# A change to a kernel

A Trainium2 kernel in raw Bass. Each change is traced through the code before it is run; then its result is given, and at the end why.

## The inputs

From the reference program:

~~~python
kernel_name = 'mk_vit_tower_d4_tok_img1024_r4_225faa'
~~~

The reference program's inputs, by name, type and shape:

~~~text
x: float32 [32, 3, 96, 96]
L0_tok_weight: float32 [256, 768]
L0_tok_class_token: float32 [1, 1, 256]
L0_tok_pos_embedding: float32 [1, 1, 256]
L0_attn_Wq: float32 [256, 256]
L0_attn_Wk: float32 [256, 256]
L0_attn_Wv: float32 [256, 256]
L0_attn_u: float32 [16, 16]
L0_attn_v: float32 [16, 16]
L0_attn_Wo: float32 [256, 256]
L0_attn_bo: float32 [256]
L0_ffn_w1: float32 [1024, 256]
L0_ffn_conv_w: float32 [1024, 1, 3]
L0_ffn_conv_b: float32 [1024]
L0_ffn_w2: float32 [256, 1024]
L1_attn_W1: float32 [256, 256]
L1_attn_b1: float32 [256]
L1_attn_W2: float32 [16, 256]
L1_attn_b2: float32 [16]
L1_attn_W3: float32 [16, 256]
L1_attn_b3: float32 [16]
L1_attn_A: float32 [256, 16]
L1_ffn_W1: float32 [4, 256, 1024]
L1_ffn_b1: float32 [4, 1024]
L1_ffn_W2: float32 [4, 1024, 256]
L1_ffn_b2: float32 [4, 256]
L1_ffn_Wu: float32 [256, 1]
L1_ffn_bu: float32 [1]
L2_attn_W_in: float32 [256, 1024]
L2_attn_conv_w: float32 [4, 1, 512]
L2_attn_conv_b: float32 [512]
L2_attn_W_x: float32 [512, 96]
L2_attn_W_dt: float32 [64, 512]
L2_attn_b_dt: float32 [512]
L2_attn_A_log: float32 [512, 16]
L2_attn_D: float32 [512]
L2_attn_W_out: float32 [512, 256]
L2_ffn_router_w: float32 [256, 16]
L2_ffn_gate_w: float32 [16, 256, 256]
L2_ffn_up_w: float32 [16, 256, 256]
L2_ffn_down_w: float32 [16, 256, 256]
L3_attn_w_ln1: float32 [256]
L3_attn_w_ln2: float32 [256]
L3_attn_W_qkvz: float32 [256, 3072]
L3_attn_W_ba: float32 [256, 16]
L3_attn_conv_w: float32 [2048, 4]
L3_attn_dt_bias: float32 [8]
L3_attn_A_log: float32 [8]
L3_attn_gate_norm_w: float32 [128]
L3_attn_W_out: float32 [1024, 256]
L3_attn_W_router: float32 [256, 8]
L3_attn_W_gate_e: float32 [8, 256, 128]
L3_attn_W_up_e: float32 [8, 256, 128]
L3_attn_W_down_e: float32 [8, 128, 256]
L3_ffn_w_ln1: float32 [256]
L3_ffn_Wq: float32 [256, 1024]
L3_ffn_Wkva: float32 [256, 64]
L3_ffn_Wkvb: float32 [32, 512]
L3_ffn_Wo: float32 [1024, 256]
L3_ffn_w_ln2: float32 [256]
L3_ffn_Wgate: float32 [256, 8]
L3_ffn_expert_bias: float32 [8]
L3_ffn_Wg: float32 [8, 256, 128]
L3_ffn_Wu: float32 [8, 256, 128]
L3_ffn_Wd: float32 [8, 128, 256]
L3_ffn_sWg: float32 [1, 256, 128]
L3_ffn_sWu: float32 [1, 256, 128]
L3_ffn_sWd: float32 [1, 128, 256]
~~~

## The kernel

This version passes the check below. Parts that the changes do not touch are left out, as marked.

~~~python
import math
from contextlib import ExitStack
import concourse.bass as bass
import numpy as np
from concourse import mybir
ALU = mybir.AluOpType
ACT = mybir.ActivationFunctionType
F32 = mybir.dt.float32
F32R = mybir.dt.float32r
BF16 = mybir.dt.bfloat16
U32 = mybir.dt.uint32
X = mybir.AxisListType.X
P = 128
B, S, D = 32, 37, 256
G = 3
TT = G * S
NT = 11
T = NT * TT
KC = D // P
NCH = 3
CH = T // NCH
BANK = 512
ROWS = [(0, 96), (96, TT)]
ROUND = 12582912.0
def sems(nc, stack, names):
    made = {n: nc.alloc_semaphore(n) for n in names.split()}
    for sem in made.values():
        nc.gpsimd.nop().then_inc(sem, 1)
    nc.all_engine_barrier()
    stack.callback(lambda: nc.clear_and_free_semaphores(list(made.values())))
    return made
def bufs(nc, stack):
    def sb(name, shape, dt=F32):
        return stack.enter_context(nc.sbuf_tensor(name, shape, dt))
    def ps(name, shape, dt=F32):
        return stack.enter_context(nc.psum_tensor(name, shape, dt))
    return sb, ps
def chain(eng, sem, at=0):
    n = [0]
    def link(ins):
        n[0] += 1
        ins.then_inc(sem, 1)
        eng.wait_ge(sem, at + n[0] + 1)
    link.count = lambda: n[0]
    return link
def flat2(ap):
    return ap.rearrange("p a d -> p (a d)")
def span(i, n):
    return slice(i * n, (i + 1) * n) if isinstance(i, int) else bass.ds(i * n if n > 1 else i, n)
def norm_transpose(nc, name, h, xT, ident, eps, center, w_dram=None, w_plus=0.0, x_tok=None, turn=True,
                   loads=(), ahead=()):
    with ExitStack() as stack:
        sb, ps = bufs(nc, stack)
        s = sems(nc, stack, " ".join(f"{name}_{x}" for x in (
# ... lines 55 to 57 left out
        xn = x_tok if x_tok is not None else sb(f"{name}_xn", [TT, NT, D])
        stats = sb(f"{name}_stats", [TT, NT, 6])
        mv = sb(f"{name}_mv", [TT, NT, 2])
        var = sb(f"{name}_var", [TT, NT])
        half = sb(f"{name}_half", [TT, NT])
        rstd = sb(f"{name}_rstd", [TT, NT])
        shift = sb(f"{name}_shift", [TT, NT])
        w = sb(f"{name}_w", [P, KC])
        pt = ps(f"{name}_pt", [P, KC * NCH, BANK])
        groups = [(0, 4), (4, 8), (8, NT)] if turn else []
        halves = [(0, 6), (6, NT)]
        ACT_TILES = (2, 5, 9)
        block = stack.enter_context(nc.Block())
        @block.sync
        def _(sp):
            if w_dram is not None:
                sp.dma_start(w[:, :], w_dram).then_inc(s["w_loaded"], 16)
            for dst, src in loads:
                sp.dma_start(dst, src).then_inc(s["loaded"], 16)
            for dst, src, landed in ahead:
                sp.dma_start(dst, src).then_inc(landed, 16)
            if loads:
                sp.wait_ge(s["loaded"], 16 * len(loads) + 1)
        @block.vector
        def _(dve):
            link = chain(dve, s["v"])
            nc.vector.memset(half[:, :], -0.5)
            for a, b in halves:
# ... lines 86 to 91 left out
                mean, v = (flat2(mv[:, a:b, k:k + 1]) for k in range(2))
                if center:
                    ins = nc.vector.tensor_scalar(var[:, a:b], v, 1.0, eps, ALU.mult, ALU.add)
                else:
                    link(nc.vector.tensor_tensor(shift[:, a:b], mean, mean, ALU.mult))
                    ins = nc.vector.scalar_tensor_tensor(var[:, a:b], v, eps, shift[:, a:b], ALU.add, ALU.add)
                ins.then_inc(s["var_ready"], 1)
            if w_dram is not None:
                dve.wait_ge(s["w_loaded"], 17)
                nc.vector.tensor_scalar(w[:, :], w[:, :], w_plus, None, ALU.add).then_inc(s["w_ready"], 1)
                dve.wait_ge(s["w_ready"], 2)
            for n, (a, b) in enumerate(halves):
# ... lines 104 to 107 left out
                for t in range(a, b):
                    if t in ACT_TILES:
                        continue
                    if center:
                        ins = nc.vector.tensor_scalar(xn[:, t, :], h[:, t, :], mv[:, t, 0:1], rstd[:, t:t + 1],
                                                      ALU.subtract, ALU.mult)
                    else:
                        ins = nc.vector.tensor_scalar(xn[:, t, :], h[:, t, :], rstd[:, t:t + 1], None, ALU.mult)
                    ins.then_inc(s["x_dve"], 1)
            for g, (a, b) in enumerate(groups):
                dve.wait_ge(s["turned"], KC * g + 2)
# ... lines 119 to 122 left out
        def _(pool):
            for n, (a, b) in enumerate(halves):
                pool.wait_ge(s["var_ready"], n + 2)
                nc.gpsimd.tensor_tensor(rstd[:, a:b], var[:, a:b], half[:, a:b], ALU.pow).then_inc(s["rstd_ready"], 1)
        @block.tensor
        def _(pe):
            for g, (a, b) in enumerate(groups):
                for k in range(KC):
                    for t in range(a, b):
                        if k == 0:
                            before = sum(x < t for x in ACT_TILES)
                            if t in ACT_TILES:
                                pe.wait_ge(s["x_act"], before + 2)
                            else:
                                pe.wait_ge(s["x_dve"], t - before + 2)
                        last = nc.tensor.transpose(pt[:, k * NCH + g, (t - a) * TT:(t - a + 1) * TT],
                                                   xn[:, t, k * P:(k + 1) * P], ident[0:TT, 0:TT])
                    last.then_inc(s["turned"], 1)
        @block.scalar
        def _(act):
            for t in ACT_TILES:
# ... lines 144 to 147 left out
                if center:
                    ins = nc.scalar.activation(xn[:, t, :], h[:, t, :], ACT.Identity, scale=rstd[:, t:t + 1],
                                               bias=shift[:, t:t + 1])
                else:
                    ins = nc.scalar.activation(xn[:, t, :], h[:, t, :], ACT.Copy, scale=rstd[:, t:t + 1])
                ins.then_inc(s["x_act"], 1)
            if w_dram is not None:
                act.wait_ge(s["w_ready"], 2)
            for g, (a, b) in enumerate(groups):
                act.wait_ge(s["turned"], KC * g + 3)
                nc.scalar.activation(xT[:, 1, a * TT:b * TT], pt[:, NCH + g, 0:(b - a) * TT], ACT.Copy,
                                     scale=w[:, 1:2] if w_dram is not None else 1.0).then_inc(s["done"], 1)
def stage_tok(nc, d, h, ident):
    DIN = 768
    NK = DIN // P
    with ExitStack() as stack:
        sb, ps = bufs(nc, stack)
        parts = [(0, 4), (4, 8), (8, NT)]
        s = sems(nc, stack, "tok_w_in tok_add_in tok_v tok_wsum tok_wtot tok_wq_ready tok_ss tok_ms tok_r "
# ... lines 167 to 177 left out
        add = sb("tok_addend", [TT, NT, D])
# ... lines 179 to 182 left out
        half = sb("tok_halfb", [TT, NT])
# ... lines 184 to 190 left out
        pt = [ps(f"tok_pt{u}", [P, 1024], BF16) for u in range(2)]
        po = [ps(f"tok_po{u}", [P, BANK]) for u in range(2)]
        block = stack.enter_context(nc.Block())
        @block.sync
        def _(sp):
            sp.dma_start(w[:, :, :], d["tok_w"]).then_inc(s["tok_w_in"], 16)
            for g, (a, b) in enumerate(parts):
                for lo, hi in ROWS:
                    sp.dma_start(x[lo:hi, a:b, :], d["patches"][lo:hi, a:b, :]).then_inc(s[f"tok_x{g}"], 16)
            for lo, hi in ROWS:
                sp.dma_start(add[lo:hi, :, :], d["tok_addend"][lo:hi]).then_inc(s["tok_add_in"], 16)
                sp.dma_start(pos[lo:hi, :], d["tok_pos"][lo:hi]).then_inc(s["tok_add_in"], 16)
# ... lines 203 to 226 left out
        def _(pool):
            pool.wait_ge(s["tok_half"], 2)
            for g, (a, b) in enumerate(parts):
                pool.wait_ge(s["tok_ms"], g + 2)
                nc.gpsimd.tensor_tensor(r[:, a:b], ms[:, a:b], half[:, a:b], ALU.pow).then_inc(s["tok_r"], 1)
                if g == 0:
                    pool.wait_ge(s["tok_add_in"], 65)
                for t in range(a, b):
                    nc.gpsimd.tensor_tensor(h[:, t, :], add[:, t, :], pos[:, :], ALU.add).then_inc(s["tok_base"], 1)
# ... lines 236 to 324 left out
def stage_attn0(nc, d, h, xT, ident):
    H, HG = 16, 8
    QG = 4
    NB = H // QG
    W = QG * S
    PG = (H + G - 1) // G
    with ExitStack() as stack:
        sb, ps = bufs(nc, stack)
# ... lines 333 to 345 left out
        s = sems(nc, stack, "a_zero a_qk_mm a_qk_done a_sw_mm a_sw_done a_qpad "
# ... lines 347 to 361 left out
        sm = sb("a_sm", [TT, H])
# ... lines 363 to 369 left out
        block = stack.enter_context(nc.Block())
        @block.tensor
        def _(pe):
# ... lines 373 to 406 left out
            def values(i):
                pe.wait_ge(s["a_xrep"], i + 2)
                pe.wait_ge(s["a_vexp"], i + 1)
                for q in range(G):
                    for k in range(KC):
                        last = nc.tensor.matmul(psV[0:TT, q // 2, (q % 2) * D:(q % 2 + 1) * D],
                                                xrep[:, k, q, :, :].rearrange("p a j -> p (a j)"), wv[:, k, :],
                                                start=(k == 0), stop=(k == KC - 1))
                last.then_inc(s["a_v_mm"], 1)
# ... lines 416 to 453 left out
        def _(act):
# ... lines 455 to 460 left out
            with act.Fori(0, NT) as i:
                act.wait_ge(s["a_max"], i + 2)
                act.wait_ge(s["a_turned"], i + 1)
                nc.scalar.activation(e[:, :, :], m1[:, :, :, :].rearrange("p b h j -> p (b h) j"), ACT.Exp,
                                     scale=0.25).then_inc(s["a_exp"], 1)
# ... lines 466 to 468 left out
                nc.scalar.activation(pT[:, 4, :], psT[0:TT, 1, 0:TT], ACT.Copy).then_inc(s["a_v2"], 1)
                nc.scalar.activation(pT[0:S, 5, :], psT[0:S, 1, TT:2 * TT], ACT.Copy).then_inc(s["a_v2"], 1)
# ... lines 471 to 475 left out
                nc.scalar.activation(oT[0:16, 5, :], psT[0:16, 1, TT:2 * TT], ACT.Copy).then_inc(s["a_oT"], 1)
        @block.gpsimd
        def _(pool):
# ... lines 479 to 483 left out
            with pool.Fori(0, NT) as i:
                pool.wait_ge(s["a_scores"], i + 1)
                for c in range(KC):
                    src = kT[:, c, bass.ds(i * TT, TT)].rearrange("p (q j) -> p q j", q=G)
# ... lines 488 to 500 left out
        def _(dve):
            dve.wait_ge(s["a_zero"], 2)
            n = 0
            for w in range(2):
                for c in range(KC):
                    for t in range(NCH):
                        dve.wait_ge(s["a_qk_mm"], n + 2)
                        src = psS[:, n % 4, 0:CH]
# ... lines 509 to 518 left out
            def rotate(i):
# ... lines 520 to 531 left out
                for m in range(2):
                    ins = nc.vector.tensor_tensor(r[m][:, :, :], r[m][:, :, :], rt[m][:, :, :], ALU.add)
                ins.then_inc(s["a_rot"], 1)
            def softmax(i):
# ... lines 536 to 552 left out
                nc.vector.tensor_tensor(sc, sc, mx[:, :].unsqueeze(2).broadcast_to([TT, H, S]),
                                        ALU.subtract).then_inc(s["a_max"], 1)
# ... lines 555 to 560 left out
            def values(i):
                dve.wait_ge(s["a_v_mm"], i + 2)
                dve.wait_ge(s["a_pv"], i + 1)
                for q in range(G):
                    last = nc.vector.tensor_tensor(vexp[:, q, :], psV[0:TT, q // 2, (q % 2) * D:(q % 2 + 1) * D],
                                                   vmask[:, :], ALU.mult)
                last.then_inc(s["a_vexp"], 1)
# ... lines 568 to 621 left out
def stage_ffn0(nc, d, h, xT, ident):
# ... lines 623 to 625 left out
    with ExitStack() as stack:
        sb, ps = bufs(nc, stack)
# ... lines 628 to 634 left out
        s = sems(nc, stack, "f_v f_v2 f_v3 f_ones f_wsum f_wtot f_wq f_xq f_turned f_qT f_diag f_bc_mm f_bc "
# ... lines 636 to 650 left out
        bc = sb("f_bcb", [P, T])
# ... lines 652 to 657 left out
        pt = ps("f_pt", [P, 4, 2 * BANK], BF16)
# ... lines 659 to 663 left out
        block = stack.enter_context(nc.Block())
        @block.scalar
        def _(act):
# ... lines 667 to 678 left out
            def first_tap(c, u):
                act.wait_ge(s["f_hp"], 3 * c + 4)
                act.wait_ge(s["f_silu"], c)
                nc.scalar.activation(acc[u][:, :, :], hp[u][:, :, 0:S], ACT.Identity, scale=flat2(cw[:, span(c, 1), 0:1]),
                                     bias=cb[:, span(c, 1)]).then_inc(s["f_conv1"], 1)
# ... lines 684 to 688 left out
            nc.scalar.activation(acc[0][:, :, :], hp[0][:, :, 0:S], ACT.Identity, scale=cw[:, 0, 0:1],
                                 bias=cb[:, 0:1]).then_inc(s["f_conv1"], 1)
# ... lines 691 to 746 left out
        def _(pool):
            for u in range(2):
                nc.gpsimd.memset(hp[u][:, :, :], 0.0).then_inc(s["f_edge"], 1)
            for g, (a, b) in enumerate(groups):
                pool.wait_ge(s["f_bc2"], g + 2)
                nc.gpsimd.tensor_tensor(act1[:, 0:MP, a * TT:b * TT], act1[:, 0:MP, a * TT:b * TT],
                                        bc[:, a * TT:b * TT].unsqueeze(1).broadcast_to([P, MP, (b - a) * TT]), ALU.mult
                                        ).then_inc(s["f_scaled"], 1)
        @block.vector
        def _(dve):
            link = chain(dve, s["f_v"])
            nc.vector.memset(ones[:, :], 1.0).then_inc(s["f_ones"], 1)
            link(nc.vector.tensor_copy(identb[:, :], ident[:, :]))
            link(nc.vector.tensor_reduce(mx[:, :], x[:, :, :], X, ALU.max, apply_absolute_value=True))
# ... lines 761 to 770 left out
            for n, (w, wq) in enumerate(((w1, w1q), (w2, w2q))):
                link(nc.vector.tensor_scalar(w[:, :], w[:, :], wscale[:, n:n + 1], None, ALU.mult))
                link(nc.vector.tensor_scalar(w[:, :], w[:, :], ROUND, -ROUND, ALU.add, ALU.add))
                link(nc.vector.tensor_scalar(flat2(wq[:, :, :]), w[:, :], 1.0, -1.0, ALU.min, ALU.max))
# ... lines 775 to 780 left out
            for g, (a, b) in enumerate(groups):
                last = nc.vector.tensor_copy(bc[:, a * TT:b * TT], pm[:, g, 0:(b - a) * TT])
# ... lines 783 to 786 left out
            def widened(c, u):
                if u is not None:
                    dve.wait_ge(s["f_conv3"], c)
                for t in range(NCH):
                    dve.wait_ge(s["f_h_mm"], 3 * c + t + 2)
                    nc.vector.tensor_tensor(hp[u or 0][:, t * NB:(t + 1) * NB, 1:S + 1],
                                            pm[:, t, 0:CH].rearrange("p (b j) -> p b j", j=S),
                                            bc[:, t * CH:(t + 1) * CH].rearrange("p (b j) -> p b j", j=S),
                                            ALU.mult).then_inc(s["f_hp"], 1)
            def taps(c, u):
                dve.wait_ge(s["f_conv1"], c + 2)
                dve.wait_ge(s["f_hp"], 3 * c + 4)
                tap = [flat2(cw[:, span(c, 1), n:n + 1]) for n in range(3)]
# ... lines 800 to 803 left out
            def largest(c):
                dve.wait_ge(s["f_silu"], c + 2)
                dve.wait_ge(s["f_amax"], c + 1)
                one = flat2(act1[:, span(c, 1), :])
                link2(nc.vector.scalar_tensor_tensor(amax[:, :], one, -1.0, amax[:, :], ALU.mult, ALU.max))
                nc.vector.tensor_tensor(amax[:, :], one, amax[:, :], ALU.max).then_inc(s["f_amax"], 1)
            link2 = chain(dve, s["f_v2"])
# ... lines 811 to 813 left out
            with dve.Fori(1, FC // 2) as i:
                link2 = chain(dve, s["f_v2"], 4 * (i - 1) + 1)
# ... lines 816 to 819 left out
            link2 = chain(dve, s["f_v2"], 4 * (FC // 2 - 1) + 1)
# ... lines 821 to 823 left out
            link3 = chain(dve, s["f_v3"])
            for g, (a, b) in enumerate(groups):
                dve.wait_ge(s["f_max_turned"], g + 2)
                nc.vector.tensor_reduce(mx[:, a:b], pm[0:TT, 0, 0:(b - a) * P].rearrange("p (t f) -> p t f", f=P),
                                        X, ALU.max).then_inc(s["f_max"], 1)
# ... lines 829 to 833 left out
            nc.vector.tensor_tensor(diag[:, :, :], eye, sc[:, :].unsqueeze(2).broadcast_to([TT, NT, TT]), ALU.mult
                                    ).then_inc(s["f_diag2"], 1)
            dve.wait_ge(s["f_bc2_mm"], 2)
            for g, (a, b) in enumerate(groups):
                nc.vector.tensor_copy(bc[:, a * TT:b * TT], pm[:, g, 0:(b - a) * TT]).then_inc(s["f_bc2"], 1)
            def add(g):
                for n in range(*groups[g]):
                    dve.wait_ge(s["f_out_mm"], n + 2)
                    nc.vector.scalar_tensor_tensor(h[:, n, :], pm[0:TT, n % NCH, 0:D], inv[:, n:n + 1], h[:, n, :],
                                                   ALU.mult, ALU.add).then_inc(s["f_hdone"], 1)
            for g, (a, b) in enumerate(groups):
                part = act1[:, :, a * TT:b * TT]
                dve.wait_ge(s["f_bc2"], g + 2)
                link3(nc.vector.tensor_tensor(part[:, MP:, :], part[:, MP:, :],
                                              bc[:, a * TT:b * TT].unsqueeze(1).broadcast_to([P, FC - MP, (b - a) * TT]),
                                              ALU.mult))
                dve.wait_ge(s["f_scaled"], g + 2)
                link3(nc.vector.tensor_scalar(part, part, ROUND, -ROUND, ALU.add, ALU.add))
                nc.vector.tensor_scalar(hq[:, :, a * TT:b * TT], part, 127.0, -128.0, ALU.min, ALU.max
                                        ).then_inc(s["f_hq"], 1)
                if g:
                    add(g - 1)
            add(NCH - 1)
def layout_ffn0(i, o):
    o["f_w1"] = cols(i["L0_ffn_w1"].T, KC).reshape(P, -1)
    o["f_w2"] = cols(i["L0_ffn_w2"].T, 8).reshape(P, -1)
# ... lines 860 to 865 stand in the diff
    return (w, bias, n), [(w[:, :, :], w_dram), (bias[:, :], bias_dram)]
def projected(nc, name, xT, layer, dst):
    w, bias, n = layer
    with ExitStack() as stack:
        _, ps = bufs(nc, stack)
        s = sems(nc, stack, f"{name}_mm {name}_done")
        s_mm, s_done = (s[f"{name}_{k}"] for k in ("mm", "done"))
        per = BANK // n
        parts = [(a, min(a + per, NT)) for a in range(0, NT, per)]
        NBK = min(4, len(parts))
        pp = ps(f"{name}_pp", [P, NBK, BANK])
        block = stack.enter_context(nc.Block())
        @block.tensor
        def _(pe):
            for m, (a, b) in enumerate(parts):
                if m >= NBK:
                    pe.wait_ge(s_done, m - NBK + 2)
                for t in range(a, b):
                    for k in range(KC):
                        last = nc.tensor.matmul(pp[0:TT, m % NBK, (t - a) * n:(t - a + 1) * n],
                                                xT[:, k, t * TT:(t + 1) * TT], w[:, k, :], start=(k == 0),
                                                stop=(k == KC - 1))
                last.then_inc(s_mm, 1)
        @block.vector
        def _(dve):
            for m, (a, b) in enumerate(parts):
                dve.wait_ge(s_mm, m + 2)
                nc.vector.tensor_tensor(dst[:, a:b, :],
                                        pp[0:TT, m % NBK, 0:(b - a) * n].rearrange("p (t n) -> p t n", n=n),
                                        bias[:, :].unsqueeze(1).broadcast_to([TT, b - a, n]), ALU.add
                                        ).then_inc(s_done, 1)
def stage_gate1(nc, d, h, xT, ident):
    N = 16
    W = D + 2 * N
# ... lines 900 to 938 stand in the diff
        block = stack.enter_context(nc.Block())
        @block.scalar
        def _(act):
            for k in range(KC):
                nc.scalar.activation(xh[:, k, :], xT[:, k, :], ACT.Copy).then_inc(s[f"{name}_high"], 1)
        @block.vector
        def _(dve):
            for k in range(KC):
                dve.wait_ge(s[f"{name}_high"], k + 2)
                nc.vector.tensor_tensor(xl[:, k, :], xT[:, k, :], xh[:, k, :].bitcast(F32), ALU.subtract
                                        ).then_inc(s[f"{name}_low"], 1)
def first_weights(sb, name, w_dram):
    w = sb(f"{name}_wb0", list(w_dram.shape[1:]))
    return w, [(w[:, :], w_dram[0])]
def experts(nc, name, w_dram, w0, gates, xh, xl, h, E, U, FC, gated, up_bias=None):
    I = FC * P
    NU = 2 if gated else 1
    UPW = NU * KC * I
    BW = UPW + FC * D
    biases = up_bias is not None
    WC = BW + (D if biases else 0)
    UP = 3 * FC
    NS = 3
    LAG = 1 if FC > 2 else 2
    RB = min(2, (U + 1) // 2)
    with ExitStack() as stack:
        sb, ps = bufs(nc, stack)
        names = ("up_mm act prod high low acc down_mm ones ones_r bias_in " +
                 " ".join(f"used{u}" for u in range(U)) + " " +
                 " ".join(f"w{r} wh{r} split{r}" for r in range(RB))).split()
        made = sems(nc, stack, " ".join(f"{name}_{k}" for k in names))
        s = {k[len(name) + 1:]: v for k, v in made.items()}
# ... lines 971 to 977 left out
        pu = ps(f"{name}_pu", [P, 2, NU, BANK])
        po = ps(f"{name}_po", [P, 4, BANK])
# ... lines 980 to 983 left out
        block = stack.enter_context(nc.Block())
# ... lines 985 to 994 left out
        def hid_at(u, g):
            return GROUPS[g][0] * TT if LAG == 2 else (u * 3 + g) % 2 * 4 * TT
        def slot(t, u, g):
            bank, half = divmod(t - GROUPS[g][0], 2)
            return po[0:TT, (u * 3 + g) % 2 * 2 + bank, half * D:(half + 1) * D]
        @block.sync
        def _(sp):
            if biases:
                sp.dma_start(b1[:, :], up_bias).then_inc(s["bias_in"], 16)
            def fetch(i, u):
                r, q = raw(i, u)
                sp.wait_ge(s[f"split{r}"], q + 1)
                sp.dma_start(w[r][:, :], w_dram[span(i * U + u, 1)].rearrange("a p w -> p (a w)")
                             ).then_inc(s[f"w{r}"], 16)
            for u in range(1, U):
                fetch(0, u)
            if L:
                with sp.Fori(1, L + 1) as i:
                    for u in range(U):
                        fetch(i, u)
        @block.gpsimd
        def _(pool):
            with pool.Fori(0, E // U) as i:
                for u in range(U):
                    r, q = raw(i, u)
                    pool.wait_ge(s[f"wh{r}"], q + 2)
                    nc.gpsimd.tensor_tensor(wl[u][:, :], w[r][:, :], wh[u][:, :].bitcast(F32), ALU.subtract
                                            ).then_inc(s[f"split{r}"], 1)
        @block.tensor
        def _(pe):
            def up(i, u, g):
                lo, hi = GROUPS[g]
                N = (hi - lo) * TT
                N += N % 2
                e = i * U + u
                if g == 0:
                    r, q = raw(i, u)
                    pe.wait_ge(s[f"split{r}"], q + 2)
                for f in range(FC):
                    n = g * FC + f
                    pe.wait_ge(s["prod"], e * UP + n + 1)
                    for m in range(NU):
                        dst = pu[:, (n + u * UP) % 2, m, 0:N]
                        for k in range(KC):
                            at = (m * KC + k) * I + f * P
                            w_hi, w_lo = wh[u][:, at:at + P], wl[u][:, at:at + P]
                            x_hi, x_lo = xh[:, k, lo * TT:lo * TT + N], xl[:, k, lo * TT:lo * TT + N]
                            nc.tensor.matmul(dst, w_lo, x_hi, start=(k == 0), stop=False)
                            nc.tensor.matmul(dst, w_hi, x_lo, start=False, stop=False)
                            last = nc.tensor.matmul(dst, w_hi, x_hi, start=False, stop=(k == KC - 1))
                    last.then_inc(s["up_mm"], 1)
            def down(i, u, g):
                lo, hi = GROUPS[g]
                e = i * U + u
                pe.wait_ge(s["low"], e * UP + (g + 1) * FC + 3)
                for t in range(lo, hi):
                    if (t - lo) % 2 == 0:
                        a, b = GROUPS[(g + 1) % 3]
# ... lines 1053 to 1085 left out
        def _(act):
            def weights(i, u):
# ... lines 1088 to 1090 left out
                nc.scalar.activation(wh[u][:, :], w[r][:, :], ACT.Copy).then_inc(s[f"wh{r}"], 1)
            def main(i, u, n):
                g, f = divmod(n, FC)
                lo, hi = GROUPS[g]
                N = (hi - lo) * TT
# ... lines 1096 to 1098 left out
                src = pu[:, (n + u * UP) % 2, 0, 0:N]
                if gated:
                    nc.scalar.activation(sg[:, n % NS, 0:N], src, ACT.Silu).then_inc(s["act"], 1)
# ... lines 1102 to 1131 left out
        def _(dve):
# ... lines 1133 to 1150 left out
            def unit(i, u, g, before):
                lo, hi = GROUPS[g]
                N = (hi - lo) * TT
                for f in range(FC):
                    n = g * FC + f
                    m = (i * U + u) * UP + n
                    if gated:
                        dve.wait_ge(s["act"], m + 2)
                        nc.vector.tensor_tensor(sg[:, n % NS, 0:N], sg[:, n % NS, 0:N],
                                                pu[:, (n + u * UP) % 2, 1, 0:N], ALU.mult).then_inc(s["prod"], 1)
# ... lines 1161 to 1182 left out
def stage_ffn1(nc, d, h, xT, ident):
    E = 4
    with ExitStack() as stack:
        sb, ps = bufs(nc, stack)
        layer, loads = linear(sb, "ep", d["e_wu"], 1, d["e_bu"])
        w0, w_load = first_weights(sb, "e", d["e_w"])
        turn = sb("e_turn", [TT, E, E])
        norm_transpose(nc, "en", h, xT, ident, 1e-5, True,
                       loads=loads + [(turn[:, :, :], d["e_turn"])] + w_load)
# ... lines 1192 to 1194 left out
        with ExitStack() as inner:
            sb2, _ = bufs(nc, inner)
            s = sems(nc, inner, "e_u e_v")
# ... lines 1198 to 1202 left out
            def _(act):
                nc.scalar.activation(u[:, :, :], z[:, :, :], ACT.Sigmoid).then_inc(s["e_u"], 1)
            @block.vector
            def _(dve):
                link = chain(dve, s["e_v"])
                dve.wait_ge(s["e_u"], 2)
                for r in range(E):
# ... lines 1210 to 1215 left out
                    dst = gates if r == 0 else t
# ... lines 1217 to 1238 left out
def stage_scan(nc, d, h, xT, ident):
    DI, R, N, K = 512, 64, 16, 4
    C = DI // P
    SP = S + K - 1
    NB = (B + 1) // NCH
    W = C * CH
    with ExitStack() as stack:
        sb, ps = bufs(nc, stack)
# ... lines 1247 to 1252 left out
        with ExitStack() as inner:
            sb2, ps2 = bufs(nc, inner)
            w_in = sb2("s_w_in", [P, KC, 2 * DI])
# ... lines 1256 to 1265 left out
            s = sems(nc, inner, "s_edge s_u s_log s_px_mm s_x s_tap0 s_taps s_xc_done s_res_done s_dbl_mm s_dbl s_dt_mm "
# ... lines 1267 to 1270 left out
            ln = sb2("s_lnb", [P, NCH, C, CH])
# ... lines 1272 to 1274 left out
            def _(sp):
                sp.wait_ge(s["s_dbl"], NCH + 1)
                for t in range(NCH):
                    for m in range(2):
                        sp.dma_start(bc_dram[t, :, m, :], xdbl[R + m * N:R + (m + 1) * N, t * CH:(t + 1) * CH]
                                     ).then_inc(s["s_bc_out"], 16)
                sp.wait_ge(s["s_bc_out"], 6 * 16 + 1)
# ... lines 1282 to 1307 left out
            def _(act):
                nc.scalar.activation(a[:, :, :], a[:, :, :], ACT.Exp).then_inc(s["s_a_exp"], 1)
                def first_tap(c):
# ... lines 1311 to 1313 left out
                    nc.scalar.activation(acc[c % 2][:, :, :], xp[c % 2][:, :, 0:S], ACT.Identity, scale=cw[:, c, 0:1],
                                         bias=cb[:, c:c + 1]).then_inc(s["s_tap0"], 1)
# ... lines 1316 to 1331 left out
                for t in range(NCH):
                    act.wait_ge(s["s_dt"], C * (t + 1) + 1)
                    nc.scalar.activation(e[:, t, :, :], delta[:, t, :, :], ACT.Abs).then_inc(s["s_e"], 1)
                for t in range(NCH):
                    act.wait_ge(s["s_e"], NCH + t + 1)
                    nc.scalar.activation(e[:, t, :, :], e[:, t, :, :], ACT.Exp, scale=-1.0).then_inc(s["s_e"], 1)
                    act.wait_ge(s["s_e"], NCH + t + 2)
                    nc.scalar.activation(ln[:, t, :, :], e[:, t, :, :], ACT.Ln, bias=1.0).then_inc(s["s_ln"], 1)
            @block.gpsimd
            def _(pool):
                for n in range(2):
                    nc.gpsimd.memset(xp[n][:, :, :], 0.0).then_inc(s["s_edge"], 1)
                for t in range(NCH):
                    pool.wait_ge(s["s_u"], t + 2)
                    lf, ef = (flat2(x[:, t, :, :]) for x in (ln, e))
                    nc.gpsimd.tensor_tensor(lf, lf, ef, ALU.subtract).then_inc(s["s_log"], 1)
            @block.vector
            def _(dve):
# ... lines 1350 to 1360 left out
                def taps(c):
                    dve.wait_ge(s["s_x"], 3 * c + 4)
                    dve.wait_ge(s["s_tap0"], c + 2)
                    for k in range(1, K):
                        ins = nc.vector.scalar_tensor_tensor(acc[c % 2][:, :, :], xp[c % 2][:, :, k:k + S],
# ... lines 1366 to 1368 left out
                        else:
                            ins.then_inc(s["s_taps"], 1)
# ... lines 1371 to 1400 left out
        with ExitStack() as inner:
# ... lines 1402 to 1411 left out
            s = sems(nc, inner, "c_du c_dg c_w c_zero c_exp c_da c_dbu c_scan c_vec c_pool c_sum c_ym c_out_mm c_out "
                     + " ".join(f"c_bc{n}" for n in range(N)))
            du = sb2("c_dub", [P, NCH, C, CH])
            bc = [sb2(f"c_bcb{n}", [P, 2, CH]) for n in range(N)]
# ... lines 1416 to 1426 left out
            def slot(t, n):
                bank, half = divmod(n - done[t], 2)
# ... lines 1429 to 1452 left out
            def _(act):
                act.wait_ge(s["c_zero"], 2)
                for k, (u, n) in enumerate(at):
# ... lines 1456 to 1458 left out
                    for c in range(HC):
                        last = nc.scalar.activation(da[k % 2][:, c * CH:(c + 1) * CH], delta[:, t, c0 + c, :], ACT.Exp,
                                                    scale=a[:, n, c0 + c:c0 + c + 1])
                    last.then_inc(s["c_exp"], 1)
                    act.wait_ge(s["c_exp"], k + 2)
                    nc.scalar.activation(da[k % 2][:, 0:HW].rearrange("p (b j) -> p b j", j=S)[:, :, 0:1],
                                         zero[:, :].unsqueeze(2), ACT.Copy).then_inc(s["c_da"], 1)
# ... lines 1466 to 1523 left out
            def _(dve):
# ... lines 1525 to 1528 left out
                def evict(u):
                    t, c0 = units[u]
                    dve.wait_ge(s["c_sum"], (u + 1) * N + 1)
# ... lines 1532 to 1577 left out
def router(sb, name, w_dram, bias_dram, iota_dram, E):
    layer, loads = linear(sb, name, w_dram, E, bias_dram)
    iota = sb(f"{name}_iota", [TT, E])
    return layer, iota, loads + [(iota[:, :], iota_dram)]
def top2_gates(nc, name, logits, gates, iota, ident, E, capacity=None):
    with ExitStack() as stack:
        sb, ps = bufs(nc, stack)
        made = sems(nc, stack, " ".join(f"{name}_{k}" for k in "v max exp hot turned cum back m8 idx".split()))
# ... lines 1586 to 1595 left out
        pt = ps(f"{name}_pt", [P, NCH, BANK])
        pb = ps(f"{name}_pb", [P, BANK])
        block = stack.enter_context(nc.Block())
        @block.scalar
        def _(act):
            act.wait_ge(s["max"], 2)
            nc.scalar.activation(p[:, :, :], p[:, :, :], ACT.Exp).then_inc(s["exp"], 1)
        @block.tensor
        def _(pe):
            if capacity is not None:
# ... lines 1606 to 1610 left out
                last.then_inc(s["turned"], 1)
# ... lines 1612 to 1617 left out
        def _(dve):
# ... lines 1619 to 1621 left out
            nc.vector.tensor_tensor(p[:, :, :], logits[:, :, :], mx[:, :].unsqueeze(2).broadcast_to(wide),
                                    ALU.subtract).then_inc(s["max"], 1)
            dve.wait_ge(s["exp"], 2)
# ... lines 1625 to 1646 left out
            else:
                last.then_inc(s["hot"], 1)
                link(nc.vector.memset(one[:, :], 1.0))
                dve.wait_ge(s["turned"], 2)
# ... lines 1651 to 1668 left out
def pool_dma_sems(nc, stack, names):
    made = {n: nc.alloc_semaphore(n) for n in names.split()}
    stack.callback(lambda: nc.clear_and_free_semaphores(list(made.values())))
    return made
def capacity_experts(nc, d, x, xT, layer, tables, w, w_in, w_dram, h, ident):
    E, F, J = 16, 2, 3
    I = F * P
    UPW = 2 * KC * I
    WC = UPW + F * D
    CW = J * PASS
    RB, XB, LEAD = len(w), 4, 4
    w_r, bias_r, _ = layer
    iota, base, sel, ranks, token = tables
    with ExitStack() as stack:
        sb, ps = bufs(nc, stack)
        s = sems(nc, stack, "mt_x_out mt_logit_mm mt_v mt_max mt_exp mt_hot mt_turned mt_rank mt_rank_mm mt_ids mt_m8 "
# ... lines 1685 to 1687 left out
        g = pool_dma_sems(nc, stack, " ".join(f"me_x{b}" for b in range(XB)) + " "
# ... lines 1689 to 1718 left out
        pt = ps("me_pt", [P, KC, BANK])
        pu = [ps(f"me_pu{f}", [P, 2, BANK]) for f in range(F)]
        po = ps("me_po", [P, 2 * BANK])
        turned = [pu[0][:, 0, :], pu[0][:, 1, :], pu[1][:, 0, :]]
        block = stack.enter_context(nc.Block())
# ... lines 1724 to 1726 left out
        def _(sp):
            def weights(e):
                if e >= RB:
                    sp.wait_ge(s["me_split"], e - RB + 2)
                sp.dma_start(w[e % RB][:, :], w_dram[e]).then_inc(w_in[e % RB], 16)
# ... lines 1732 to 1745 left out
        def _(act):
            def high_weights(e):
                if e >= 3:
                    act.wait_ge(s["me_down_mm"], e - 3 + 2)
                act.wait_ge(w_in[e % RB], (e // RB + 1) * 16 + 1)
                nc.scalar.activation(wh[e % 3][:, :], w[e % RB][:, :], ACT.Copy).then_inc(s["me_hi"], 1)
# ... lines 1752 to 2001 left out
def stage_moe2(nc, d, h, xT, ident):
    E, RB = 16, 8
    with ExitStack() as stack:
        sb, _ = bufs(nc, stack)
        layer, loads = linear(sb, "mp", d["m_router"], E, d["m_zero"])
# ... lines 2007 to 2015 left out
        w_in = [s[f"m_w_in{b}"] for b in range(RB)]
# ... lines 2017 to 2030 left out
def stage_delta(nc, d, h, xT, ident):
    HK, HV, DK, K = 4, 8, 128, 4
    CV = 2 * HK + HV
    NQ = 2 * HK
    SP = S + K - 1
    PAD = T // NCH // S * SP
    W2 = HK * TT
    with ExitStack() as stack:
        sb, ps = bufs(nc, stack)
# ... lines 2040 to 2049 left out
        with ExitStack() as inner:
# ... lines 2051 to 2078 left out
            RUN = PAD - K + 1
            @block.sync
            def _(sp):
                for c in range(2, CV):
                    sp.wait_ge(s["dc_lo"], c)
                    sp.dma_start(w[c % 2][:, :], d["d_w_qkv"][c]).then_inc(s[f"dc_w{c % 2}"], 16)
# ... lines 2085 to 2171 left out
            def _(pool):
                for x in (xh, xl):
                    nc.gpsimd.memset(x[:, :, :, 0:K - 1].bitcast(F32), 0.0).then_inc(s["dc_edge"], 1)
                for c in range(CV):
                    u = c % 2
                    pool.wait_ge(s["dc_hi"], c + 2)
                    nc.gpsimd.tensor_tensor(wl[u][:, :], w[u][:, :], wh[u][:, :].bitcast(F32), ALU.subtract
                                            ).then_inc(s["dc_lo"], 1)
                pool.wait_ge(s["dc_ss"], 2)
                nc.gpsimd.tensor_tensor(flat2(ss[:, :, :]), flat2(ss[:, :, :]), flat2(half[:, :, :]), ALU.pow
                                        ).then_inc(s["dc_r"], 1)
# ... lines 2183 to 2625 left out
        sb, ps = bufs(nc, stack)
        E = 8
        w0, w_load = first_weights(sb, "de", d["d_w_e"])
        layer, iota, loads = router(sb, "dr", d["d_router"], d["m_zero"][:, 0:E], d["m_iota"][:, 0:E], E)
# ... lines 2630 to 2656 left out
def stage_mla(nc, d, h, xT, ident):
    H, HD, NOPE = 16, 64, 32
    C = H * HD // P
    with ExitStack() as stack:
        sb, ps = bufs(nc, stack)
# ... lines 2662 to 2713 left out
            def _(act):
                for n, (_, m, _, _) in enumerate(jobs):
                    act.wait_ge(s["lp_mm"], n + 2)
                    if n >= 2:
                        act.wait_ge(s["lp_rot"], n)
                    nc.scalar.activation(raw[n % 2][0:m, :].rearrange("p (t n) -> p t n", t=NCH), pp[0:m, :, 0:CH],
                                         ACT.Copy).then_inc(s["lp_raw"], 1)
                for c in range(C):
                    act.wait_ge(s["lp_k_mm"], c + 2)
                    nc.scalar.activation(kT[:, c, :].rearrange("p (t n) -> p t n", t=NCH),
                                         (pp, pw)[c % 2][:, :, 0:CH], ACT.Copy).then_inc(s["lp_k"], 1)
# ... lines 2725 to 2742 left out
        with ExitStack() as inner:
# ... lines 2744 to 2747 left out
            NQ = H // QH
# ... lines 2749 to 2769 left out
            def _(sp):
                for dst, src in ((wv[:, :], "l_wv"), (wo[:, :, :], "l_wo"), (neg[:, :], "l_neg")):
                    sp.dma_start(dst, d[src]).then_inc(s["la_in"], 16)
            @block.gpsimd
            def _(pool):
                nc.gpsimd.memset(kx[:, :, :, :], 0.0).then_inc(s["la_zero"], 1)
                with pool.Fori(0, NT) as i:
                    pool.wait_ge(s["la_s_mm"], i + 1)
                    nc.gpsimd.tensor_copy(qs[:, :, :], q[:, :, bass.ds(i * TT, TT)]).then_inc(s["la_qs"], 1)
                    pool.wait_ge(s["la_v_mm"], i + 1)
                    nc.gpsimd.tensor_copy(lat[:, :], ckv[0:NOPE, bass.ds(i * TT, TT)]).then_inc(s["la_lat"], 1)
# ... lines 2781 to 2842 left out
                def values(i):
                    pe.wait_ge(s["la_lat"], i + 2)
                    pe.wait_ge(s["la_vc"], i + 1)
                    nc.tensor.matmul(psV[0:TT, :], lat[:, :], wv[:, :], start=True, stop=True).then_inc(s["la_v_mm"], 1)
# ... lines 2847 to 2956 left out
        sb, ps = bufs(nc, stack)
# ... lines 2958 to 2960 left out
        layer, iota, loads = router(sb, "lr", d["l_router"], d["l_bias"], d["m_iota"][:, 0:E], E)
# ... lines 2962 to 2974 left out
            def _(dve):
                nc.vector.memset(one[:, :, :], 1.0).then_inc(s["l_one_set"], 1)
# ... lines 2977 to 3014 left out
            def _(dve):
                nc.vector.tensor_tensor(h[:, :, :], h[:, :, :], r[:, :, :], ALU.add).then_inc(
                    s[f"{name}_added"], 1)
# ... lines 3018 to 3034 left out
    add = np.zeros((B + 1, S, D), f)
# ... lines 3036 to 3044 left out
        sb, _ = bufs(nc, stack)
        h = sb("h", [TT, NT, D])
        xT = sb("xT", [P, KC, T + 1])
        ident = sb("ident", [P, P])
# ... lines 3049 to 3054 left out
            def _(pool):
                nc.gpsimd.memset(xT[:, :, T:], 0.0)
                nc.gpsimd.memset(ident[:, :], 0.0).then_inc(s["start_zero"], 1)
                pool.wait_ge(s["start_zero"], 2)
                nc.gpsimd.affine_select(out=ident[:, :], in_=ident[:, :], compare_op=ALU.not_equal, fill=1.0,
                                        base=0, pattern=[[-1, P]], channel_multiplier=1).then_inc(s["start_ident"], 1)
                pool.wait_ge(s["start_ident"], 2)
            if h0 is not None:
                @block.sync
                def _(sp):
                    sp.dma_start(h[:, :, :], h0).then_inc(s["start_h0"], 16)
                    sp.wait_ge(s["start_h0"], 17)
# ... lines 3067 to 3074 left out
            def _(sp):
                n = NT - 1
                tiled = flat[0:n * TT, :].rearrange("(t p) d -> p t d", p=TT)
                for lo, hi in ROWS:
                    sp.dma_start(tiled[lo:hi], h[lo:hi, 0:n, :]).then_inc(s["out_written"], 16)
                rest = B * S - n * TT
                for lo, hi in ((0, 64), (64, rest)):
                    sp.dma_start(flat[n * TT + lo:n * TT + hi, :], h[lo:hi, n, :]).then_inc(s["out_written"], 16)
                sp.wait_ge(s["out_written"], 65)
# ... lines 3084 to 3095 left out
~~~

## The check

Each version is built for the chip and then run in the instruction-level simulator with its race detector on. The run must end, and the outputs must be finite and agree with the reference within bounds. A version can fail by a data race, a semaphore race, a deadlock, NaN or inf, wrong values, a read of memory that it has not written, or a refusal by the build. The simulator fills memory that was never written with NaN and refuses most reads of bytes that still belong to an earlier tile.

## Change 1, to the kernel above

~~~diff
--- before.py
+++ after.py
@@ -860,6 +860,83 @@
     o["f_cw"] = cols(i["L0_ffn_conv_w"].reshape(-1, 3), 8)
     o["f_cb"] = i["L0_ffn_conv_b"].reshape(8, P).T
 GROUPS = [(0, 4), (4, 8), (8, NT)]
+def fresh(nc, stack, names):
+    made = {n: nc.alloc_semaphore(n) for n in names.split()}
+    nc.all_engine_barrier()
+    stack.callback(lambda: nc.clear_and_free_semaphores(list(made.values())))
+    return made
+HALVES = [(0, 6), (6, NT)]
+ACT_TILES = (2, 5, 9)
+def norm_dve(nc, dve, s, link, h, xn, small, eps, center, w=None, w_plus=0.0):
+    stats, mv, var, half, rstd, shift = small
+    nc.vector.memset(half[:, :], -0.5)
+    for a, b in HALVES:
+        for t in range(a, b):
+            last = nc.vector.bn_stats(stats[:, t, :], h[:, t, :])
+        link(last)
+        for t in range(a, b):
+            last = nc.vector.bn_aggr(mv[:, t, :], stats[:, t, :])
+        link(last)
+        mean, v = (flat2(mv[:, a:b, k:k + 1]) for k in range(2))
+        if center:
+            ins = nc.vector.tensor_scalar(var[:, a:b], v, 1.0, eps, ALU.mult, ALU.add)
+        else:
+            link(nc.vector.tensor_tensor(shift[:, a:b], mean, mean, ALU.mult))
+            ins = nc.vector.scalar_tensor_tensor(var[:, a:b], v, eps, shift[:, a:b], ALU.add, ALU.add)
+        ins.then_inc(s["var"], 1)
+    if w is not None:
+        dve.wait_ge(s["w_loaded"], 16)
+        nc.vector.tensor_scalar(w[:, :], w[:, :], w_plus, None, ALU.add).then_inc(s["w_ready"], 1)
+        dve.wait_ge(s["w_ready"], 1)
+    for n, (a, b) in enumerate(HALVES):
+        dve.wait_ge(s["rstd"], n + 1)
+        if center:
+            nc.vector.scalar_tensor_tensor(shift[:, a:b], flat2(mv[:, a:b, 0:1]), -1.0, rstd[:, a:b], ALU.mult,
+                                           ALU.mult).then_inc(s["shift"], 1)
+        for t in range(a, b):
+            if t in ACT_TILES:
+                continue
+            if center:
+                ins = nc.vector.tensor_scalar(xn[:, t, :], h[:, t, :], mv[:, t, 0:1], rstd[:, t:t + 1],
+                                              ALU.subtract, ALU.mult)
+            else:
+                ins = nc.vector.tensor_scalar(xn[:, t, :], h[:, t, :], rstd[:, t:t + 1], None, ALU.mult)
+            ins.then_inc(s["x_dve"], 1)
+def norm_pool(nc, pool, s, small):
+    stats, mv, var, half, rstd, shift = small
+    for n, (a, b) in enumerate(HALVES):
+        pool.wait_ge(s["var"], n + 1)
+        nc.gpsimd.tensor_tensor(rstd[:, a:b], var[:, a:b], half[:, a:b], ALU.pow).then_inc(s["rstd"], 1)
+def norm_act(nc, act, s, h, xn, small, center):
+    stats, mv, var, half, rstd, shift = small
+    for t in ACT_TILES:
+        n = sum(t >= b for _, b in HALVES)
+        if center:
+            act.wait_ge(s["shift"], n + 1)
+            ins = nc.scalar.activation(xn[:, t, :], h[:, t, :], ACT.Identity, scale=rstd[:, t:t + 1],
+                                       bias=shift[:, t:t + 1])
+        else:
+            act.wait_ge(s["rstd"], n + 1)
+            ins = nc.scalar.activation(xn[:, t, :], h[:, t, :], ACT.Copy, scale=rstd[:, t:t + 1])
+        ins.then_inc(s["x_act"], 1)
+def norm_turn(nc, pe, s, xn, ident, at):
+    for g, (a, b) in enumerate(GROUPS):
+        for k in range(KC):
+            for t in range(a, b):
+                if k == 0:
+                    before = sum(x < t for x in ACT_TILES)
+                    if t in ACT_TILES:
+                        pe.wait_ge(s["x_act"], before + 1)
+                    else:
+                        pe.wait_ge(s["x_dve"], t - before + 1)
+                last = nc.tensor.transpose(at(g, k)[:, (t - a) * TT:(t - a + 1) * TT], xn[:, t, k * P:(k + 1) * P],
+                                           ident[0:TT, 0:TT])
+            last.then_inc(s["turned"], 1)
+def norm_small(sb, name):
+    return [sb(f"{name}_{n}", shape) for n, shape in (
+        ("stats", [TT, NT, 6]), ("mv", [TT, NT, 2]), ("varb", [TT, NT]), ("halfb", [TT, NT]), ("rstdb", [TT, NT]),
+        ("shiftb", [TT, NT]))]
+NORM_SEMS = "v w_loaded w_ready var rstd shift x_dve x_act turned xt_dve xt_act"
 def linear(sb, name, w_dram, n, bias_dram):
     w = sb(f"{name}_w", [P, KC, n])
     bias = sb(f"{name}_bias", [TT, n])
@@ -900,39 +977,100 @@
     with ExitStack() as stack:
         sb, ps = bufs(nc, stack)
         x = sb("g_x", [TT, NT, D])
-        pre = sb("g_pre", [TT, NT, W])
-        layer, loads = linear(sb, "gp", d["g_w"], W, d["g_bias"])
-        norm_transpose(nc, "gn", h, xT, ident, 1e-5, True, x_tok=x, loads=loads)
-        projected(nc, "gp", xT, layer, pre)
-        s = sems(nc, stack, "g_v g_abs g_exp g_ln")
-        e = sb("g_e", [TT, NT, D])
+        pre = sb("g_preb", [TT, NT, W])
+        e = sb("g_eb", [TT, NT, D])
         ln = sb("g_lnb", [TT, NT, D])
-        u = sb("g_u", [TT, NT, D])
+        u = sb("g_ub", [TT, NT, D])
         bc = sb("g_bc", [TT, NT, N])
-        sm = sb("g_sm", [TT, NT])
+        sm = sb("g_smb", [TT, NT])
+        small = norm_small(sb, "g")
+        (w, bias, _), loads = linear(sb, "gp", d["g_w"], W, d["g_bias"])
+        pt = ps("g_pt", [P, KC * NCH, BANK])
+        pg = ps("g_pg", [P, 2, BANK])
+        s = fresh(nc, stack, " ".join(f"g_{n}" for n in (NORM_SEMS + " w_in mm pre e ln abs exp out").split()))
+        s = {k[2:]: v for k, v in s.items()}
         block = stack.enter_context(nc.Block())
+        ROOM = [pg[0:TT, 0, 0:W], pg[0:TT, 1, 0:W]] + [pt[0:TT, b, 0:W] for b in (0, 1, 2, 3)]
+        LATER = [pg[0:TT, 0, 0:W], pg[0:TT, 1, 0:W]] + [pt[0:TT, b, 0:W] for b in (4, 5, 0)]
+        def room(t):
+            return ROOM[t] if t < len(ROOM) else LATER[t - len(ROOM)]
+        @block.sync
+        def _(sp):
+            for dst, src in loads:
+                sp.dma_start(dst, src).then_inc(s["w_in"], 16)
+        @block.gpsimd
+        def _(pool):
+            norm_pool(nc, pool, s, small)
+            for g, (a, b) in enumerate(GROUPS[:-1]):
+                for t in range(a, b):
+                    pool.wait_ge(s["out"], t + 1)
+                    nc.gpsimd.tensor_tensor(h[:, t, :], h[:, t, :], ln[:, t, :], ALU.add)
+        @block.tensor
+        def _(pe):
+            norm_turn(nc, pe, s, x, ident, lambda g, k: pt[:, KC * g + k, :])
+            pe.wait_ge(s["w_in"], 32)
+            for g, (a, b) in enumerate(GROUPS):
+                pe.wait_ge(s["xt_dve"], g + 1)
+                pe.wait_ge(s["xt_act"], g + 1)
+                for t in range(a, b):
+                    if t >= len(ROOM):
+                        pe.wait_ge(s["pre"], 1 if t < 10 else 3)
+                    for k in range(KC):
+                        last = nc.tensor.matmul(room(t), xT[:, k, t * TT:(t + 1) * TT], w[:, k, :], start=(k == 0),
+                                                stop=(k == KC - 1))
+                    last.then_inc(s["mm"], 1)
         @block.scalar
         def _(act):
-            nc.scalar.activation(e[:, :, :], pre[:, :, 0:D], ACT.Abs).then_inc(s["g_abs"], 1)
-            act.wait_ge(s["g_abs"], 2)
-            nc.scalar.activation(e[:, :, :], e[:, :, :], ACT.Exp, scale=-1.0).then_inc(s["g_exp"], 1)
-            act.wait_ge(s["g_exp"], 2)
-            nc.scalar.activation(ln[:, :, :], e[:, :, :], ACT.Ln, bias=1.0).then_inc(s["g_ln"], 1)
+            norm_act(nc, act, s, h, x, small, True)
+            for g, (a, b) in enumerate(GROUPS):
+                act.wait_ge(s["turned"], KC * (g + 1))
+                nc.scalar.activation(xT[:, 1, a * TT:b * TT], pt[:, KC * g + 1, 0:(b - a) * TT], ACT.Copy
+                                     ).then_inc(s["xt_act"], 1)
+            for g, (a, b) in enumerate(GROUPS):
+                act.wait_ge(s["pre"], b)
+                nc.scalar.activation(e[:, a:b, :], pre[:, a:b, 0:D], ACT.Abs).then_inc(s["abs"], 1)
+                act.wait_ge(s["abs"], g + 1)
+                nc.scalar.activation(e[:, a:b, :], e[:, a:b, :], ACT.Exp, scale=-1.0).then_inc(s["exp"], 1)
+                act.wait_ge(s["exp"], g + 1)
+                nc.scalar.activation(ln[:, a:b, :], e[:, a:b, :], ACT.Ln, bias=1.0).then_inc(s["ln"], 1)
         @block.vector
         def _(dve):
-            link = chain(dve, s["g_v"])
-            link(nc.vector.tensor_tensor(bc[:, :, :], pre[:, :, D:D + N], pre[:, :, D + N:W], ALU.mult))
-            link(nc.vector.tensor_reduce(sm[:, :], bc[:, :, :], X, ALU.add))
-            dve.wait_ge(s["g_exp"], 2)
-            link(nc.vector.tensor_scalar(u[:, :, :], e[:, :, :], 1.0, None, ALU.add))
-            link(nc.vector.scalar_tensor_tensor(u[:, :, :], u[:, :, :], -1.0, e[:, :, :], ALU.add, ALU.subtract))
-            dve.wait_ge(s["g_ln"], 2)
-            link(nc.vector.tensor_tensor(ln[:, :, :], ln[:, :, :], u[:, :, :], ALU.subtract))
-            link(nc.vector.scalar_tensor_tensor(ln[:, :, :], pre[:, :, 0:D], 0.0, ln[:, :, :], ALU.max, ALU.add))
-            link(nc.vector.tensor_tensor(ln[:, :, :], ln[:, :, :], x[:, :, :], ALU.mult))
-            link(nc.vector.tensor_tensor(ln[:, :, :], ln[:, :, :], sm[:, :].unsqueeze(2).broadcast_to([TT, NT, D]),
-                                         ALU.mult))
-            link(nc.vector.tensor_tensor(h[:, :, :], h[:, :, :], ln[:, :, :], ALU.add))
+            link = chain(dve, s["v"], -1)
+            norm_dve(nc, dve, s, link, h, x, small, 1e-5, True)
+            for g, (a, b) in enumerate(GROUPS):
+                dve.wait_ge(s["turned"], KC * g + 1)
+                nc.vector.tensor_scalar(xT[:, 0, a * TT:b * TT], pt[:, KC * g, 0:(b - a) * TT], 1.0, None, ALU.mult
+                                        ).then_inc(s["xt_dve"], 1)
+            def biased(g):
+                a, b = GROUPS[g]
+                for t in range(a, b):
+                    dve.wait_ge(s["mm"], t + 1)
+                    nc.vector.tensor_tensor(pre[:, t, :], room(t), bias[:, :], ALU.add).then_inc(s["pre"], 1)
+                dve.wait_ge(s["pre"], b)
+                link(nc.vector.tensor_tensor(bc[:, a:b, :], pre[:, a:b, D:D + N], pre[:, a:b, D + N:W], ALU.mult))
+                link(nc.vector.tensor_reduce(sm[:, a:b], bc[:, a:b, :], X, ALU.add))
+            def gated(g):
+                a, b = GROUPS[g]
+                at = slice(a, b)
+                dve.wait_ge(s["exp"], g + 1)
+                link(nc.vector.tensor_scalar(u[:, at, :], e[:, at, :], 1.0, None, ALU.add))
+                link(nc.vector.scalar_tensor_tensor(u[:, at, :], u[:, at, :], -1.0, e[:, at, :], ALU.add,
+                                                    ALU.subtract))
+                dve.wait_ge(s["ln"], g + 1)
+                link(nc.vector.tensor_tensor(ln[:, at, :], ln[:, at, :], u[:, at, :], ALU.subtract))
+                link(nc.vector.scalar_tensor_tensor(ln[:, at, :], pre[:, at, 0:D], 0.0, ln[:, at, :], ALU.max, ALU.add))
+                for t in range(a, b):
+                    nc.vector.scalar_tensor_tensor(ln[:, t, :], ln[:, t, :], sm[:, t:t + 1], x[:, t, :], ALU.mult,
+                                                   ALU.mult).then_inc(s["out"], 1)
+                if g == len(GROUPS) - 1:
+                    dve.wait_ge(s["out"], NT)
+                    link(nc.vector.tensor_tensor(h[:, at, :], h[:, at, :], ln[:, at, :], ALU.add))
+            biased(0)
+            biased(1)
+            gated(0)
+            biased(2)
+            gated(1)
+            gated(2)
 def split_x(nc, name, xT, xh, xl):
     with ExitStack() as stack:
         s = sems(nc, stack, f"{name}_high {name}_low")
~~~

### Trace

1. Hunks in order.
 - Hunk 1 adds `fresh` (semaphores with base 0), `HALVES`, `ACT_TILES`, `norm_dve`, `norm_pool`, `norm_act`, `norm_turn`, `norm_small` and `NORM_SEMS`.
 - Hunk 2 rewrites `stage_gate1`. The norm, the transposes, the projection and the gate now share one block. Tensors are `g_x`, `g_preb`, `g_eb`, `g_lnb`, `g_ub`, `g_bc`, `g_smb`, the six small ones, `gp_w` and `gp_bias`. PSUM is `pt` (6 banks) and `pg` (2 banks). Semaphores include `mm pre out turned xt_dve xt_act`. `h` for groups 0 and 1 is now added on gpsimd.

2. Base of the semaphores. `fresh` drops the `nop().then_inc`, so every count starts at 0 rather than 1. `chain(dve, s["v"], -1)` gives link n the wait `-1 + n + 1 = n`, which is right. The DMA wait is `pe.wait_ge(s["w_in"], 32)` for two loads of 16. That is the full sum, so both have landed. `pool_dma_sems` also allocates without the extra increment. The first half's `var` wait is 1 and the second's is 2, one increment each.

3. Space. `pt` takes 6 banks and `pg` takes 2, 8 in all. The previous norm and projection tensors went with their helper calls, so PSUM fits exactly. In SBUF the wide tensors match the former ones: four of 11264 bytes and one of 11·288·4 = 12672. Growth is small.

4. Norm counts. In `norm_turn`, t=0 waits `x_dve` 1 and t=1 waits 2. t=2 waits `x_act` 1. t=3 has before=1 and waits `x_dve` 3, the third DVE tile (0, 1, 3). t=10 has before=3 and waits 8, the last of eight. Activation tiles 2 and 5 wait `shift` 1, and tile 9 waits 2. All agree with the producers.

5. Transposes. Group g, half k goes to bank 2g+k, at most 4·111 = 444 columns. `turned` is 2g+1 after k=0 and 2g+2 after k=1. DVE waits `KC * g + 1` and reads bank 2g. ACT waits `KC * (g + 1)` and reads bank 2g+1. Does PE write a bank that one of them reads? It has moved on to other banks, and its matmuls wait for `xt_dve` and `xt_act` at g+1.

6. Room map for the projection. t=0 uses pg0, 1 pg1, 2 pt0, 3 pt1, 4 pt2, 5 pt3. From `LATER`: t=6 pg0, 7 pg1, 8 pt4, 9 pt5, 10 pt0. Each is 288 fp32 columns, inside one bank.
 - t=2 and 3 overwrite pt0 and pt1, which the group-0 copies have read (`xt_dve`≥1, `xt_act`≥1).
 - t=4 and 5 overwrite pt2 and pt3, covered by the value 2 of both.
 - t=8 and 9 overwrite pt4 and pt5, covered by the value 3.
 - t=10 overwrites pt0, last read as the room of t=2. It waits `pre` 3, which is the increment of exactly that read.

7. Reuse of pg0 and pg1. The wait is `pe.wait_ge(s["pre"], 1 if t < 10 else 3)`.
 - t=6 writes pg0. The reader is `biased(0)` at t=0, which raises `pre` to 1. Closed.
 - t=7 writes pg1. The reader is `nc.vector.tensor_tensor(pre[:, t, :], room(t), bias[:, :], ALU.add)` at t=1, which raises `pre` to 2 only on completion. The wait before the write is still 1.

8. Can another wait supply that order for t=7? In group 1, PE waits `xt_dve` 2 and `xt_act` 2. DVE issues all three `xt_dve` copies before `biased(0)`, and ACT issues all three of its copies before it waits on `pre`. Neither says anything about the t=1 read. `w_in` and `turned` do not either. The only PE wait tied to `biased` is `pre`, and at t=7 it asks for 1. The read of pg1 by DVE and the overwrite by PE therefore have no order.

9. Is the overlap plausible in time? DVE starts `biased(0)` after its third xT copy, while PE needs only `xt_dve` 1 for t=0..3 and 2 for t=4 and 5. PE is then likely parked at t=6 on `pre` 1. Once t=0's add completes, DVE begins the t=1 add on pg1 while PE runs t=6's two matmuls and goes directly on to t=7. The Trainium skill says that TensorE writing and VectorE reading one bank and quadrant at once is a `PSUM_COLLISION`, and that PSUM must be guarded by bank. Even where the matmuls arrive late, nothing orders the pair.

10. `h` on gpsimd. Pool waits `out` t+1. DVE increments `out` per tile from 0 to 7 in `gated(0)` and `gated(1)`, so pool reads finished `ln` tiles. Earlier reads of `h` by ACT reach DVE through `x_act`, `turned`, the matmuls and `mm`. DVE adds only tiles 8..10 after `out` 11, disjoint from pool's tiles. Operands are SBUF only, legal for gpsimd.

11. Gate chain. ACT waits `pre` 4, 8, 11 before Abs, then `abs` before the in-place Exp and `exp` before Ln. DVE waits `exp` and `ln` at g+1. `bias` is safe because `mm` follows PE's `w_in` wait. Deadlock: `biased(1)` needs `mm` 8, whose t=6 and t=7 need `pre` 1, already given by `biased(0)`. `biased(2)` needs `mm` 11 and `pre` 3, also given. No cycle.

12. Weighing. Counts, banks and legality close except at t=7. There the matmul into `pg` bank 1 is released by `pre` 1 while its previous reader signals 2. A race detector working on ordering meets this on every schedule, before any value comparison. The forecast is a data race on PSUM between the tensor engine's write and the vector engine's read.

Verdict before the run: it fails with a data race (chance of passing: 6 in 100).

### Result

The version failed with a data race.

~~~text
PsumBankConflict: PSUM bank conflict (core 0): PE WRITE(g_pg) and the earlier DVE READ(g_pg) both use PSUM bank 7, partitions 0-31, and nothing orders them: the earlier instruction is DVE instruction #600 and engine PE is only synchronized with DVE instructions through #599.
Prior Instruction I-2241 : DVE TensorTensor wait:S[g_mm]>=2 out=[dt.float32@g_preb_set+288:[[3168, 111], [1, 288]]] in=[dt.float32@g_pg_set+512:[[1024, 111], [1, 288]], dt.float32@gp_bias_set:[[288, 111], [1, 288]]] op=AluOpType.add  update:S[g_pre]++1
Current Instruction I-2144 :  PE Matmult wait:S[g_pre]>=1 out=[dt.float32@g_pg_set+512:[[1024, 111], [1, 288]]] in=[dt.float32@gp_w_set:[[576, 128], [1, 288]], dt.float32@xT_set+777:[[2444, 128], [1, 111]]] start_tensor_calc=True stop_tensor_calc=False tile_size=(128, 128) tile_position=(0, 0) 
~~~

## Trying a fix

Step 7 found this. I-2144 is the t=7 matmul into `g_pg_set+512`, waiting `g_pre` 1; I-2241 is the t=1 add (`g_mm` 2), which raises `g_pre` to 2. The wait must rise per room: 1, 2, then 3, which t=10 already needs.

~~~diff
--- before.py
+++ after.py
@@ -1015,5 +1015,5 @@
                 for t in range(a, b):
                     if t >= len(ROOM):
-                        pe.wait_ge(s["pre"], 1 if t < 10 else 3)
+                        pe.wait_ge(s["pre"], min(t - len(ROOM) + 1, 3))
                     for k in range(KC):
                         last = nc.tensor.matmul(room(t), xT[:, k, t * TT:(t + 1) * TT], w[:, k, :], start=(k == 0),
~~~

Tiles 6 and 7 now wait for `pre` 1 and 2, the reads of their own banks, and tile 10 keeps 3. Tiles 8 and 9 also ask for 3, which `biased(0)` supplies from `mm` 3, so no cycle arises. No space is added. The remaining risk is a fault hidden behind the first, such as the unsignalled `h` additions on gpsimd meeting a later reader; the printed counts otherwise close. Chance of passing: 88 in 100.

The patched version passed the check.

The passing run confirms the order at the reported pair and shows no second fault, the unsignalled `h` additions included; the patched version was not run on a chip. The patch cures the fault and adds a little order. "The wait must rise per room" is too wide: tiles 8 and 9 need no `pre` wait, as `xt_dve` and `xt_act` at 3 free their rooms. The value 3 puts them behind the t=2 read as well, which their rooms do not need; the t=1 read is already covered by the wait of tile 7, which PE passes first.

## Why change 1 failed

The rule is that a quadrant of a PSUM bank being read may be overwritten by another engine only after a wait or an all-engine barrier that covers the completion of that read. It follows from the Trainium skill's PSUM rule to guard by bank and quadrant.

Before the change, `projected` kept it with `pe.wait_ge(s_done, m - NBK + 2)`, which rises by one with each reused bank.

A run on a chip could go wrong: the skill page gives `PSUM_COLLISION` and wrong read data if the two accesses overlap.

The trace in hindsight. Steps 7 and 8 decided it and hold. The counts of steps 3, 4 and 6 hold too: eight banks, eight DVE tiles for `x_dve` 8, and `pre` 3 for t=10. Step 9's "PE is then likely parked at t=6" is a timing guess that no run shows, and the finding does not need it. The patched version keeps the gpsimd adds on `h`, the room map and the gate chain of steps 6, 10 and 11 with only the `pre` wait altered, so the doubts closed there held in the simulator.

To carry over. When several tiles rotate through PSUM banks and one counting semaphore marks their release, work out for each reused bank which tile read it last, and check that before its write the writing engine has waited for at least that tile's own increment, or for another signal that covers the read. A smaller constant shared by the group does not give that order.
